# A change to a kernel

A Trainium2 kernel in raw Bass. Each change is traced through the code before it is run; then its result is given, and at the end why.

## The inputs

The reference program's inputs, by name, type and shape:

~~~text
L0_attn_a_x: float32 [8, 512, 128]
L0_attn_a_W_in: float32 [128, 256]
L0_attn_a_b_in: float32 [256]
L0_attn_a_W_gate: float32 [128, 256]
L0_attn_a_b_gate: float32 [256]
L0_attn_a_conv_w: float32 [256, 1, 4]
L0_attn_a_conv_b: float32 [256]
L0_attn_a_A_log: float32 [256, 16]
L0_attn_a_D_skip: float32 [256]
L0_attn_a_W_delta: float32 [256, 256]
L0_attn_a_b_delta: float32 [256]
L0_attn_a_W_B: float32 [256, 16]
L0_attn_a_W_C: float32 [256, 16]
L0_attn_a_W_out: float32 [256, 128]
L0_attn_a_b_out: float32 [128]
L0_attn_b_w_qkv: float32 [128, 384]
L0_attn_b_b_qkv: float32 [384]
L0_attn_b_w_out: float32 [128, 128]
L0_attn_b_b_out: float32 [128]
L0_ffn_wg: float32 [8, 128]
L0_ffn_bg: float32 [8]
L0_ffn_Wgate: float32 [8, 512, 128]
L0_ffn_Wup: float32 [8, 512, 128]
L0_ffn_Wdown: float32 [8, 128, 512]
~~~

## The kernel

This version passes the check below. Parts that the changes do not touch are left out, as marked.

~~~python
import concourse.bass as bass
from concourse import mybir
from contextlib import ExitStack
def hybrid_layer_kernel(nc, x, w_in, b_in, w_gate, b_gate, conv_w, conv_b, a_log, d_skip, w_delta,
                        b_delta, w_b, w_c, ssm_w_out, ssm_b_out, w_qkv, b_qkv, att_w_out, att_b_out,
                        router_w, router_b, ffn_gate, ffn_up, ffn_down, att_consts, moe_consts, out, stages=None):
    fp32 = mybir.dt.float32
    bf16 = mybir.dt.bfloat16
    ALU = mybir.AluOpType
    ACT = mybir.ActivationFunctionType
    AX = mybir.AxisListType
    if stages is None:
        stages = ("ssm", "moe", "att", "moe")
    B, L, D = x.shape
    P = 128
    T = B * L // P
    TB = L // P
# ... lines 18 to 24 left out
    HC = HID // P
    EPS = 1e-5
    TH = T // 2
    NB = (2 * P * TH + E * (P - 1)) // P
# ... lines 29 to 34 stand in the diff
    DECAYS = 4
    NH = 16
    DH = D // NH
    G = 4
    R = NH // G
    STRIDE, WINDOW = 32, 64
    KS_N = L // STRIDE
    BAND = P + 2 * WINDOW
    reach = [(WINDOW if t == 0 else 0, BAND - (WINDOW if t == TB - 1 else 0)) for t in range(TB)]
    TERMS_Q = (0, 0, 0, 1, 1, 2)
    TERMS_K = (0, 1, 2, 0, 1, 0)
    TR = len(TERMS_Q) * DH
    ctx = ExitStack()
    with ctx:
# ... lines 49 to 52 left out
        ts, ds = bass.ts, bass.ds
        bank = [ctx.enter_context(nc.psum_tensor(f"bank{i}", [P, 512], fp32)) for i in range(2)]
        score = [ctx.enter_context(nc.psum_tensor(f"score{i}", [P, 4, BAND], fp32)) for i in range(2)]
        bank += [score[i // 2][:, 2 * (i % 2):2 * (i % 2) + 2, :].rearrange("p a b -> p (a b)") for i in range(4)]
        bank += [ctx.enter_context(nc.psum_tensor(f"bank{i}", [P, 512], fp32)) for i in range(6, 8)]
        X = sb("X", [P, T, D])
        xnT = sb("xnT", [P, T * P])
        ident = sb("ident", [P, P])
        ones_row = sb("ones_row", [1, P])
        stats = sb("stats", [P, T, 6])
        mv = sb("mv", [P, T, 2])
        std = sb("std", [P, T])
        rstd = sb("rstd", [P, T])
        eps_col = sb("eps_col", [P, 1])
        zeros = sb("zeros", [P, D])
        xn = sb("xn", [P, 2, TB, D])
# ... lines 69 to 73 left out
        wd_sb = sb("wd_sb", [P, E, HC, D])
        scr = ExitStack()
        def tmp(name, shape, dt=fp32):
            return scr.enter_context(nc.sbuf_tensor(name, shape, dt))
# ... lines 78 to 81 left out
        w_out_sb = tmp("w_out_sb", [P, J, D])
        b_out_row = tmp("b_out_row", [1, D])
# ... lines 84 to 119 left out
        xna = tmp("xna", [P, T, D])
        logits = tmp("logits", [P, TH, E])
        lrank = tmp("lrank", [P, TH, E])
        rest = tmp("rest", [P, TH, E])
        one1 = tmp("one1", [P, TH, E])
# ... lines 125 to 131 stand in the diff
        n_blocks = tmp("n_blocks", [P, E])
        ends = tmp("ends", [P, E])
        starts = tmp("starts", [P, E])
# ... lines 135 to 141 stand in the diff
        expert = tmp("expert", [1, 2, WORDS], mybir.dt.int32)
        mc = tmp("mc", [P, 2 * P + E * TH + TH + NB + E + E])
        xg = tmp("xg", [P, 2, D])
        xgT = tmp("xgT", [P, 2, P])
        sg = tmp("sg", [P, 2, HID])
# ... lines 147 to 153 stand in the diff
            at += n
        before, ones_sq, keep, thresholds, counting, fall, ones_e = mc_parts
        scr.close()
        scr = ExitStack()
        xt = tmp("xt", [P, 2, L])
        wqkv_sb = tmp("wqkv_sb", [P, 3 * D])
        wo_sb = tmp("wo_sb", [P, G, D])
        bo_row = tmp("bo_row", [1, D])
        bqk_sb = tmp("bqk_sb", [P, 2])
        bv_all = tmp("bv_all", [P, NH, DH])
        bv_str = tmp("bv_str", [P, G, DH])
        consts_f = tmp("consts_f", [P, 2 * BAND + L + P])
        consts_b = tmp("consts_b", [P, 2 * BAND + L], bf16)
# ... lines 167 to 170 left out
        ks = tmp("ks", [P, 2, NH // 2, L], bf16)
        va = tmp("va", [P, 2, TB, NH, 32])
        vs_ = tmp("vs_", [P, 2, G, 32])
# ... lines 174 to 179 left out
        pt = tmp("pt", [P, 2, TB * BAND])
# ... lines 181 to 185 left out
        band_q = consts_b[:, 0:BAND]
        band_k = consts_b[:, BAND:2 * BAND]
        far_k = consts_b[:, 2 * BAND:]
        den_pick = consts_f[:, 2 * BAND + L:]
        sorted_x = [nc.dram_tensor(f"sorted_x{c}", (NB * P, D), fp32).ap() for c in range(2)]
        sorted_y = [nc.dram_tensor(f"sorted_y{c}", (NB * P, D), fp32).ap() for c in range(2)]
# ... lines 192 to 199 left out
        s_xt = sem("s_xt")
        s_xnT = sem("s_xnT")
# ... lines 202 to 249 left out
        s_ys = [sem(f"s_ys{p}") for p in range(2)]
        s_yg = [sem(f"s_yg{g}") for g in range(TB)]
        s_a1 = sem("s_a1")
        s_ad = sem("s_ad")
        s_out = sem("s_out")
        a_w = sem("a_w")
        a_cst = sem("a_cst")
        a_wo = sem("a_wo")
        a_xt = sem("a_xt")
# ... lines 259 to 264 left out
        a_v = sem("a_v")
        a_va = sem("a_va")
# ... lines 267 to 289 left out
        def _(sp):
            xv = x.rearrange("b (t p) d -> p (b t) d", p=P)
            for c in range(4):
                sp.dma_start(X[:, ts(c, T // 4), :], xv[:, ts(c, T // 4), :]).then_inc(s_x[c], 16)
            nc_allow = ctx.enter_context(nc.allow_non_contiguous_dma(reason="small per-channel vectors"))
            if "ssm" in stages:
# ... lines 296 to 307 left out
                for r in range(3):
                    loads.append((w_bc_sb[:, :, r, 0:NS], w_b.rearrange("(j p) n -> p j n", p=P)))
                    loads.append((w_bc_sb[:, :, r, NS:2 * NS], w_c.rearrange("(j p) n -> p j n", p=P)))
                assert len(loads) == 18
                for dst, src in loads:
                    sp.dma_start(dst, src).then_inc(s_w, 16)
            if "moe" in stages:
# ... lines 315 to 318 left out
                ]:
                    sp.dma_start(dst, src).then_inc(s_wf, 16)
                sp.wait_ge(s_cst, 3)
                for c in range(2):
                    sp.dma_start(sorted_x[c].rearrange("(n p) d -> p n d", p=P),
                                 zeros[:, None, :].to_broadcast([P, NB, D])).then_inc(s_z, 16)
            def moe_blocks(m, c):
                q = 2 * m + c
                sp.wait_ge(s_sc[c], 16 * 2 * TH * (m + 1))
                def load(j, p):
                    if not (isinstance(j, int) and j < 2):
                        sp.wait_ge(s_tx, q * NB + j - 1)
                    sp.dma_start(xg[:, p, :], sorted_x[c][ts(j, P), :]).then_inc(s_xl[p], 16)
                def store(j, p):
                    sp.wait_ge(s_yb, q * NB + j + 1)
                    sp.dma_start(sorted_y[c][ts(j, P), :], y_sb[:, p, :]).then_inc(s_ys[p], 16)
# ... lines 335 to 337 left out
                with sp.Fori(0, (NB - 3) // 2) as i:
# ... lines 339 to 343 left out
            def moe(k):
                m = stages[:k].count("moe")
                if k and stages[k - 1] == "ssm":
                    sp.wait_ge(s_res, B)
                elif k:
                    sp.wait_ge(a_res, B)
                sp.dma_start(mc[:, :], moe_consts).then_inc(s_mc, 16)
                if m == 0:
                    sp.dma_start(wd_sb[:, :, :, :], ffn_down).then_inc(s_wd, 16)
# ... lines 353 to 360 stand in the diff
                         (bqk_sb[:, :], b_qkv[0:2 * D].rearrange("(c p) -> p c", p=P)),
                         (bv_all[:, :, :], bv.rearrange("(a h d) -> a h d", a=1, h=NH).to_broadcast([P, NH, DH])),
                         (consts_f[:, :], att_consts)]
                for r in range(R):
                    loads.append((bv_str[ts(r, 32), :, :],
                                  bv.rearrange("(g r d) -> r g d", g=G, r=R)[r:r + 1].to_broadcast([32, G, DH])))
                for dst, src in loads:
                    sp.dma_start(dst, src).then_inc(a_w, 16)
                sp.wait_ge(a_cst, 1)
                for r in range(R):
                    sp.dma_start(wo_sb[32 * r:32 * r + DH, :, :],
                                 att_w_out.rearrange("(g r d) n -> r d g n", g=G, r=R)[r]).then_inc(a_wo, 16)
                def stack(b, p):
                    sp.wait_ge(a_sp, 2 * b + 2)
                    if not (isinstance(b, int) and b < 2):
                        sp.wait_ge(a_pv, NH * (b - 1))
                    sp.dma_start(qk_dram[p].rearrange("c t p n -> p c t n"), qk_p[:, :, :, :]).then_inc(a_st, 16)
                    sp.wait_ge(a_st, 16 * b + 16)
                    for c, (dst, terms) in enumerate(((qs, TERMS_Q), (ks, TERMS_K))):
                        for z in range(2):
                            for i, t in enumerate(terms):
                                src = qk_dram[p, c, t].rearrange("(m z d) n -> z d m n", z=2, d=DH)[z]
                                at = 64 * z + DH * i
                                sp.dma_start(dst[at:at + DH, p, :, :], src).then_inc(a_ld[p], 16)
                def stack_max(b, p):
                    sp.wait_ge(a_mp, 2 * b + 2)
                    for z in range(2):
                        for t in range(3):
                            at = 64 * z + TR + t
                            sp.dma_start(qs[at:at + 1, p, :, :], m_p[ts(z, NH // 2), t, :]).then_inc(a_ml[p], 16)
# ... lines 391 to 393 left out
                with sp.Fori(0, (B - 2) // 2) as i:
# ... lines 395 to 397 left out
            for k, stage in enumerate(stages):
                if stage == "moe":
                    moe(k)
                elif stage == "att":
                    attention(k)
            last = stages[-1]
            if last == "moe":
                sp.wait_ge(s_ad, T * stages.count("moe"))
            elif last == "ssm":
                sp.wait_ge(s_res, B)
            else:
                sp.wait_ge(a_res, B)
            ov = out.rearrange("b (t p) d -> p (b t) d", p=P)
            for c in range(4):
                sp.dma_start(ov[:, ts(c, T // 4), :], X[:, ts(c, T // 4), :]).then_inc(s_out, 16)
            sp.wait_ge(s_out, 64)
        @block.gpsimd
        def _(pool):
# ... lines 416 to 432 left out
            def ssm_split_bc(b, p, k):
# ... lines 434 to 436 left out
                elif k == 1:
# ... lines 438 to 446 left out
            def ssm_batch(b, p, last):
                for n in range(NS):
# ... lines 449 to 456 left out
                    if not last and n == 10:
                        ssm_split_bc(b + 1, 1 - p, 0)
                        ssm_split_bc(b + 1, 1 - p, 1)
                    if not last and n == 11:
                        ssm_split_bc(b + 1, 1 - p, 2)
                    if not last and n == 14:
                        ssm_u(b + 1, 1 - p)
            if "ssm" in stages:
# ... lines 465 to 468 left out
                with pool.Fori(0, (B - 2) // 2) as i:
# ... lines 470 to 472 left out
            def moe(m):
                for c in range(2):
# ... lines 475 to 477 left out
                    for t in range(TH):
                        for k in range(2):
                            nc.gpsimd.indirect_dma_start(
                                sorted_x[c], bass.IndirectOffsetOnAxis(ap=row[:, c, k, t:t + 1], axis=0),
                                xna[:, TH * c + t, :], None).then_inc(s_sc[c], 16)
                for c in range(2):
                    q = 2 * m + c
                    for p in range(2):
                        pool.wait_ge(s_ys[p], 16 * OF_PARITY[p] * (q + 1))
# ... lines 487 to 516 stand in the diff
                    pool.wait_ge(a_sa, 2 * b + 2)
                    pool.wait_ge(a_sp, 2 * b + 1)
                    nc.gpsimd.tensor_tensor(qk_p[:, :, 2, :], qk_r[:, :, :], qk_p[:, :, 1, :], ALU.subtract).then_inc(a_sp, 1)
                def att_split_max(b, p):
                    pool.wait_ge(a_ma, 3 * b + 2)
                    nc.gpsimd.tensor_tensor(m_r[:, :], m_f[:, :], m_p[:, 0, :], ALU.subtract).then_inc(a_mp, 1)
# ... lines 523 to 541 stand in the diff
        def _(act):
            def layer_norm(k):
                for c in range(2):
                    act.wait_ge(s_var, 2 * k + c + 1)
                    if k == 0 and c == 0:
                        act.wait_ge(s_cst, 2 if stages[0] == "ssm" else 7)
                    nc.scalar.activation(std[:, ts(c, TH)], mv[:, ts(c, TH), 1], ACT.Sqrt, bias=eps_col[:, :]).then_inc(s_std, 1)
                    for b in range(c * B // 2, (c + 1) * B // 2):
                        act.wait_ge(s_xt, B * k + b + 1)
                        nc.scalar.activation(xnT[:, ts(b, L)], bank[b % 2][:, :], ACT.Copy).then_inc(s_xnT, 1)
                    if stages[k] == "moe":
# ... lines 553 to 558 stand in the diff
                if k in (0, 1):
                    nc.scalar.activation(xz[:, p, k, PAD:], ps[:, :], ACT.Identity,
                                         bias=b_in_sb[:, k:k + 1]).then_inc(s_unita, 1)
                elif k in (2, 3):
# ... lines 563 to 566 left out
                elif k in (4, 5):
                    nc.scalar.activation(lin[:, J + k - 4, :], ps[:, :], ACT.Identity,
                                         bias=conv_b_sb[:, k - 4:k - 3]).then_inc(s_unita, 1)
                elif k == 6:
                    if not (isinstance(b, int) and b == 0):
                        act.wait_ge(s_bcs, 3 * b)
                    nc.scalar.activation(bc_f[:, :], ps[0:96, :], ACT.Copy).then_inc(s_unita, 1)
                    act.wait_ge(s_unita, 9 * b + 7)
                    nc.scalar.activation(bc3[:, p, :], bc_f[:, :], ACT.Copy).then_inc(s_bc, 1)
# ... lines 576 to 586 left out
            def ssm_soft(b, k):
# ... lines 588 to 590 left out
                elif k == 1:
# ... lines 592 to 603 left out
            def ssm_row_b(b, n):
# ... lines 605 to 607 left out
                nc.scalar.activation(b_sb[:, n % ROWS_B, :], bank_b[n % 2][:, :], ACT.Copy).then_inc(s_bcp, 1)
            def ssm_batch(b, p, first, last):
                if first:
                    ssm_row_b(b, 0)
                for n in range(NS):
                    if n + 1 < NS:
                        ssm_row_b(b, n + 1)
                    elif not last:
# ... lines 616 to 623 left out
                    if not last:
                        ssm_prepare(b + 1, 1 - p, n)
            def moe_blocks(m, c):
                base = (2 * m + c) * NB
                def tokens(j, p):
# ... lines 629 to 631 left out
                    nc.scalar.activation(xgT[:, p, :], bank[5][:, 0:P], ACT.Copy).then_inc(s_xgT, 1)
# ... lines 633 to 637 left out
                def turned(j, p):
# ... lines 639 to 641 left out
                    nc.scalar.activation(hidT[:, p, :, :], bank[4][:, :].rearrange("p (c n) -> p c n", c=HC),
                                         ACT.Copy).then_inc(s_ht, 1)
# ... lines 644 to 652 left out
                with act.Fori(1, NB // 2) as i:
# ... lines 654 to 657 left out
            def att_split(b, p):
                act.wait_ge(a_qf, b + 1)
                if not (isinstance(b, int) and b == 0):
                    act.wait_ge(a_st, 16 * b)
# ... lines 662 to 667 stand in the diff
                    act.wait_ge(a_ml[1 - p], 96 * (k + p))
                nc.scalar.activation(m_f[:, :], bank[0][0:NH, :], ACT.Copy).then_inc(a_ma, 1)
                act.wait_ge(a_ma, 3 * b + 1)
                nc.scalar.activation(m_p[:, 0, :], m_f[:, :], ACT.Copy).then_inc(a_ma, 1)
                act.wait_ge(a_mp, 2 * b + 1)
                nc.scalar.activation(m_p[:, 1, :], m_r[:, :], ACT.Copy).then_inc(a_ma, 1)
            def att_exps(b, p):
                def sums(g):
                    act.wait_ge(a_pv, NH * b + R * (g + 1))
                    if not (isinstance(b, int) and b == 0 and g < 2):
                        act.wait_ge(a_on, G * b + g - 1)
                    nc.scalar.activation(ots[:, g % 2, :], bank[6 + g % 2][:, :], ACT.Copy).then_inc(a_ot, 1)
                for h_ in range(NH):
                    g = h_ // R
                    if h_ % R == 0:
                        act.wait_ge(a_tf, G * b + g + 1)
                        if not (isinstance(b, int) and b == 0 and g < 2):
                            act.wait_ge(a_pv, NH * b + R * (g - 1))
                        nc.scalar.activation(pts[:, g % 2, :], bank[1][:, :], ACT.Exp).then_inc(a_ef, 1)
                    act.wait_ge(a_t, NH * b + h_ + 1)
                    if not (isinstance(b, int) and b == 0 and h_ < 2):
                        act.wait_ge(a_pv, NH * b + h_ - 1)
                    nc.scalar.activation(pt[:, h_ % 2, WINDOW:TB * BAND - WINDOW],
                                         score[h_ % 2][:, :, :].rearrange("p a b -> p (a b)")[:, WINDOW:TB * BAND - WINDOW],
                                         ACT.Exp).then_inc(a_e, 1)
                    if h_ >= R + 1 and (h_ - R - 1) % R == 0:
                        sums((h_ - R - 1) // R)
                sums(G - 1)
            for k, stage in enumerate(stages):
                layer_norm(k)
                if stage == "ssm":
# ... lines 699 to 706 left out
                    with act.Fori(0, (B - 2) // 2) as i:
                        ssm_batch(2 * i + 1, 1, False, False)
                        ssm_batch(2 * i + 2, 0, False, False)
                    ssm_batch(B - 1, 1, False, True)
                elif stage == "moe":
# ... lines 712 to 728 stand in the diff
            def layer_norm(k):
                if k == 0:
                    pe.wait_ge(s_cst, 3)
                moe = stages[k] == "moe"
                for b in range(B):
                    p = b % 2
                    pe.wait_ge(s_xn, B * k + b + 1)
                    if B * k + b >= 2:
                        pe.wait_ge(s_xnT, B * k + b - 1)
                    for t in range(TB):
                        src = xna[:, TB * b + t, :] if moe else xn[:, p, t, :]
                        mm = nc.tensor.transpose(bank[p][:, ts(t, P)], src, ident[:, :])
# ... lines 741 to 746 stand in the diff
                pe.wait_ge(s_wf, 16 * 4)
                if c:
                    pe.wait_ge(s_row, 2 * m + c)
                for t in range(TH):
                    mm = nc.tensor.matmul(bank[7][:, ts(t, E)], xnT[:, ts(TH * c + t, P)], rw_sb[:, :], start=True,
# ... lines 752 to 758 left out
            def ssm_unit(b, p, k, part=None):
# ... lines 760 to 762 left out
                elif k == 1:
                    if not (isinstance(b, int) and b == 0):
                        pe.wait_ge(s_unita, 9 * b)
                elif k == 7:
                    if not (isinstance(b, int) and b < 2):
                        pe.wait_ge(s_res, b - 1)
                elif not part:
                    pe.wait_ge(s_unita, 9 * b + (k - 1 if k < 6 else k if k == 6 else 7))
                ps = bank_pre[(k + (k > 5)) % 2]
                xs = xnT[:, ts(b, L)]
                if k < 4:
                    w = w_in_sb if k < 2 else w_gate_sb
                    mm = nc.tensor.matmul(ps[:, :], w[:, ts(k % 2, P)], xs, start=True, stop=True)
                elif k < 6:
# ... lines 777 to 781 left out
                else:
                    pe.wait_ge(s_silu, b + 1)
                    for c in range(J):
                        w = w_bc_sb[:, c, :, :] if k == 6 else w_delta_sb[:, c, ts(k - 7, P)]
# ... lines 786 to 810 left out
            def ssm_out(b, p, last):
                pe.wait_ge(s_gt, b + 1)
                if not last:
# ... lines 814 to 816 left out
                for t in range(TB):
                    nc.tensor.matmul(bank_pre[0][:, ts(t, P)], ones_row[:, :], b_out_row[:, :], start=True, stop=False,
                                     skip_group_check=True)
                    for j in range(J):
                        mm = nc.tensor.matmul(bank_pre[0][:, ts(t, P)], gated[:, j, ts(t, P)], w_out_sb[:, j, :],
                                              start=False, stop=(j == J - 1), skip_group_check=True)
                mm.then_inc(s_op, 1)
            def ssm_batch(b, p, first, last):
# ... lines 825 to 828 left out
                for n in range(NS):
                    if n + 1 < NS:
                        ssm_row_c(b, p, n + 1)
                    elif not last:
# ... lines 833 to 835 left out
                    elif not last:
# ... lines 837 to 839 left out
                    elif not first:
                        ssm_accumulate(b - 1, NS - 1, 1)
                    if not last:
# ... lines 843 to 845 left out
                if last:
                    ssm_accumulate(b, NS - 1, 1)
                    ssm_out(b, p, True)
            def moe_blocks(m, c):
                base = (2 * m + c) * NB
                def experts(i):
                    word = pe.value_load(expert[0:1, c, ds(i, 1)], min_val=0, max_val=E ** DIGITS - 1)
                    return [(word // E ** r) % E for r in range(DIGITS)]
                def tokens(j, p):
                    pe.wait_ge(s_xl[p], 16 * ((2 * m + c) * OF_PARITY[p] + 1) + (j - p) * 8)
# ... lines 856 to 858 left out
                def gate_up(w, out, done, e, p):
                    nc.tensor.matmul(out[:, None, :], xgT[:, p, :], w[:, ds(e, 1), :], start=True, stop=True).then_inc(done, 1)
                def hidden(j, p):
# ... lines 862 to 864 left out
                    for ch in range(HC):
                        mm = nc.tensor.transpose(bank[4][:, ts(ch, P)], hid[:, p, ts(ch, P)], ident[:, :])
# ... lines 867 to 904 left out
            def att_project(b, p):
                pe.wait_ge(a_xt, b + 1)
                if isinstance(b, int) and b == 1:
                    pe.wait_ge(a_qf, 1)
                elif not (isinstance(b, int) and b == 0):
                    pe.wait_ge(a_ot, G * (b - 1))
                for c in range(2):
                    mm = nc.tensor.matmul(bank[6 + c][:, :], wqkv_sb[:, ts(c, D)], xt[:, p, :], start=True, stop=True)
                mm.then_inc(a_qk, 1)
                if not (isinstance(b, int) and b == 0):
                    pe.wait_ge(a_mx, NH * b)
                for t in range(TB):
                    nc.tensor.matmul(bank[2][:, ts(t, P)], xt[:, p, ts(t, P)], wqkv_sb[:, 2 * D:], start=True, stop=True,
                                     skip_group_check=True)
                wv = wqkv_sb[:, 2 * D:].rearrange("p (g r d) -> p r g d", g=G, r=R)
                for r in range(R):
                    mm = nc.tensor.matmul(bank[4][32 * r:32 * r + KS_N, 0:G * DH], xt[:, p, 0:L:STRIDE], wv[:, r, :, :],
                                          start=True, stop=True)
                mm.then_inc(a_v, 1)
            def att_scores(b, p, k):
# ... lines 925 to 938 left out
                for qt in range(TB):
                    lo, hi = reach[qt]
                    for g in range(G):
# ... lines 942 to 947 left out
                        for c in range(2):
                            nc.tensor.matmul(sc[:, 2 * c:2 * c + 2, :], identb[:, :],
                                             band_q[:, None, :].to_broadcast([P, 2, BAND]), start=True, stop=False,
                                             skip_group_check=True)
                        for r in range(R):
                            z, m = r // 2, 2 * g + r % 2
                            k0 = P * qt - WINDOW
                            mm = nc.tensor.matmul(sc[:, r, lo:hi], qs[64 * z:64 * z + TR, p, m, ts(qt, P)],
                                                  ks[64 * z:64 * z + TR, p, m, k0 + lo:k0 + hi], start=False, stop=True,
                                                  skip_group_check=True)
                        mm.then_inc(a_s, 1)
            def att_max(b, p):
                pe.wait_ge(a_mn, b + 1)
                for qt in range(TB):
                    mm = nc.tensor.transpose(bank[0][0:NH, ts(qt, P)], mxn[:, qt, :, :].rearrange("p z m -> p (z m)"), ident[:, :])
                mm.then_inc(a_mt, 1)
            def att_heads(b, p, k, last):
                TM = TR + 3
                def far(g):
                    if g == 0:
                        pe.wait_ge(a_va, b + 1 if last else b + 2)
# ... lines 969 to 971 left out
                    for r in range(R):
                        h_ = R * g + r
                        at = 64 * (h_ % 2)
                        mm = nc.tensor.matmul(bank[1][32 * r:32 * r + KS_N, :], ks[at:at + TM, p, h_ // 2, 0:L:STRIDE],
                                              qs[at:at + TM, p, h_ // 2, :], start=False, stop=True, skip_group_check=True)
                    mm.then_inc(a_tf, 1)
                def near(h_):
# ... lines 979 to 983 left out
                    for c in range(2):
                        nc.tensor.matmul(sc[:, 2 * c:2 * c + 2, :], identb[:, :],
                                         band_k[:, None, :].to_broadcast([P, 2, BAND]), start=True, stop=False,
                                         skip_group_check=True)
                    at = 64 * (h_ % 2)
                    for kt in range(TB):
                        lo, hi = reach[kt]
                        q0 = P * kt - WINDOW
                        mm = nc.tensor.matmul(sc[:, kt, lo:hi], ks[at:at + TM, p, h_ // 2, ts(kt, P)],
# ... lines 993 to 995 left out
                def sums(h_):
                    g, r = h_ // R, h_ % R
# ... lines 998 to 1003 left out
                    for kt in range(TB):
                        lo, hi = reach[kt]
                        q0 = P * kt - WINDOW
                        nc.tensor.matmul(acc[ts(r, 32), q0 + lo:q0 + hi], va[:, p, kt, h_, :],
                                         pt[:, h_ % 2, BAND * kt + lo:BAND * kt + hi], start=(kt == 0), stop=False,
                                         skip_group_check=True)
                    nc.tensor.matmul(acc[ts(r, 32), :], vs_[ts(r, 32), p, g, :], pts[ts(r, 32), g % 2, :],
                                     start=False, stop=True, skip_group_check=True).then_inc(a_pv, 1)
                pe.wait_ge(a_ml[p], 96 * (k + 1))
                for h_ in range(NH):
                    if h_ % R == 0:
                        far(h_ // R)
# ... lines 1016 to 1018 left out
                    if h_ >= R + 2 and (h_ - R - 2) % R == 0:
                        att_spread(b, (h_ - R - 2) // R, last)
                sums(NH - 1)
            def att_spread(b, g, last):
# ... lines 1023 to 1025 left out
                elif g == 0:
                    pe.wait_ge(a_res, b)
                elif g == G - 1 and not last:
# ... lines 1029 to 1032 left out
            def att_out(b):
                pe.wait_ge(a_on, G * (b + 1))
                for t in range(TB):
                    nc.tensor.matmul(bank[0][:, ts(t, P)], ones_row[:, :], bo_row[:, :], start=True, stop=False,
                                     skip_group_check=True)
                    for g in range(G):
                        mm = nc.tensor.matmul(bank[0][:, ts(t, P)], otn[:, g, ts(t, P)], wo_sb[:, g, :], start=False,
                                              stop=(g == G - 1), skip_group_check=True)
                mm.then_inc(a_op, 1)
            def att_step(b, p, k, project=True):
                att_heads(b, p, k, False)
                att_scores(b + 1, 1 - p, k + p)
                att_max(b + 1, 1 - p)
                att_spread(b, G - 1, False)
                if project:
                    att_project(b + 2, p)
                att_out(b)
            for k, stage in enumerate(stages):
                layer_norm(k)
                if stage == "ssm":
                    pe.wait_ge(s_xnT, B * (k + 1))
# ... lines 1054 to 1059 left out
                    with pe.Fori(0, (B - 2) // 2) as i:
                        ssm_batch(2 * i + 1, 1, False, False)
                        ssm_batch(2 * i + 2, 0, False, False)
                    ssm_batch(B - 1, 1, False, True)
                elif stage == "moe":
# ... lines 1065 to 1075 stand in the diff
                    att_step(0, 0, 0)
                    with pe.Fori(0, (B - 4) // 2) as i:
                        att_step(2 * i + 1, 1, i)
                        att_step(2 * i + 2, 0, i + 1)
                    att_step(B - 3, 1, B // 2 - 2)
                    att_step(B - 2, 0, B // 2 - 1, False)
# ... lines 1082 to 1085 left out
        def _(dve):
            vec = nc.vector
            def layer_norm(k, c):
                moe = stages[k] == "moe"
                if k and stages[k - 1] == "ssm":
                    dve.wait_ge(s_res, B)
                elif k and stages[k - 1] == "moe":
                    dve.wait_ge(s_ad, T * stages[:k].count("moe") - (TH if c == 0 else 0))
                elif k:
                    dve.wait_ge(a_res, B)
                for t in range(TH * c, TH * (c + 1)):
                    if k == 0 and t % (T // 4) == 0:
                        dve.wait_ge(s_x[4 * t // T], 16)
                    vec.bn_stats(stats[:, t, :], X[:, t, :]).then_inc(s_lnst, 1)
                dve.wait_ge(s_lnst, T * k + TH * (c + 1))
                for t in range(TH * c, TH * (c + 1)):
                    vs = vec.bn_aggr(mv[:, t, :], stats[:, t, :])
                vs.then_inc(s_var, 1)
                dve.wait_ge(s_std, 2 * k + c + 1)
                vec.reciprocal(rstd[:, ts(c, TH)], std[:, ts(c, TH)]).then_inc(s_rstd, 1)
                dve.wait_ge(s_rstd, 2 * k + c + 1)
                for b in range(c * B // 2, (c + 1) * B // 2):
                    if B * k + b >= 2:
                        dve.wait_ge(s_xt, B * k + b - 1)
                    for t in range(TB):
                        g = b * TB + t
                        dst = xna[:, g, :] if moe else xn[:, b % 2, t, :]
                        vs = vec.tensor_scalar(dst, X[:, g, :], mv[:, g, 0:1], rstd[:, g:g + 1],
                                               ALU.subtract, ALU.mult)
                    vs.then_inc(s_xn, 1)
                if moe:
                    moe_route(stages[:k].count("moe"), c)
# ... lines 1118 to 1134 left out
            def ssm_finish(b, p):
                dve.wait_ge(s_y, NS * (b + 1))
                for j in range(J):
                    vs = vec.scalar_tensor_tensor(out=gated[:, j, :], in0=act_x[:, p, j, :], scalar=d_skip_sb[:, j:j + 1],
                                                  in1=bank_y[j][:, :], op0=ALU.mult, op1=ALU.add)
                vs.then_inc(s_yd, 1)
                dve.wait_ge(s_yd, b + 1)
                vec.tensor_tensor(gated[:, :, :], gated[:, :, :], gate[:, p, :, :], ALU.mult).then_inc(s_gt, 1)
            def ssm_residual(b):
                dve.wait_ge(s_op, b + 1)
                xs = X[:, ts(b, TB), :]
                vec.tensor_tensor(xs, xs, bank_pre[0][:, :].rearrange("p (t d) -> p t d", t=TB), ALU.add).then_inc(s_res, 1)
            def ssm_batch(b, p, first, last):
                for n in range(NS):
# ... lines 1149 to 1158 left out
                    elif not first:
# ... lines 1160 to 1164 left out
                    if not last and n == 13:
                        ssm_dt(b + 1, 1 - p)
                    if not last and n == 11:
                        ssm_parts(b + 1, 1 - p)
                if last:
# ... lines 1170 to 1172 left out
            def moe_route(m, c):
# ... lines 1174 to 1203 left out
                then(vec.reciprocal(pick_w[:, c, 0, :], top[:, 4, :]))
                vec.tensor_tensor(pick_w[:, c, 1, :], top[:, 3, :], pick_w[:, c, 0, :], ALU.mult)
# ... lines 1206 to 1221 left out
                vec.tensor_copy(row[:, c, :, :], row_f[:, :, :])
# ... lines 1223 to 1234 left out
            def moe_add(m, c, t, r):
                n = (2 * m + c) * TH // 2 + r
                for k in range(2):
                    if k:
# ... lines 1239 to 1245 stand in the diff
            def moe_blocks(m, c):
                q = 2 * m + c
                base = q * NB
# ... lines 1249 to 1254 left out
                def result(j, p):
                    dve.wait_ge(s_dn, base + j + 1)
                    if not (q == 0 and isinstance(j, int) and j < 2):
                        dve.wait_ge(s_ys[p], 16 * q * OF_PARITY[p] + (j - p) * 8)
# ... lines 1259 to 1266 left out
                with dve.Fori(0, pairs - adds) as i:
                    for p in range(2):
                        step(2 * i + 4 + p, p)
                if adds:
                    for g in range(TB):
                        dve.wait_ge(s_yg[g], 16 * 2 * TB * q)
                    with dve.Fori(0, adds) as i:
# ... lines 1274 to 1283 left out
            def att_inputs(b, p):
                dve.wait_ge(a_qk, b + 1)
                if not (isinstance(b, int) and b == 0):
                    dve.wait_ge(a_sp, 2 * b)
                vec.tensor_scalar(qk_f[:, 0, :], bank[6][:, :], bqk_sb[:, 0:1], DH ** -0.5, ALU.add, ALU.mult)
                vec.tensor_scalar(qk_f[:, 1, :], bank[7][:, :], bqk_sb[:, 1:2], None, ALU.add).then_inc(a_qf, 1)
                dve.wait_ge(a_v, b + 1)
                if not (isinstance(b, int) and b < 2):
                    dve.wait_ge(a_pv, NH * (b - 1))
                vec.tensor_tensor(va[:, p, :, :, 0:DH], bank[2][:, :].rearrange("p (t h d) -> p t h d", t=TB, h=NH),
                                  bv_all[:, None, :, :].to_broadcast([P, TB, NH, DH]), ALU.add)
                for r in range(R):
                    rows = slice(32 * r, 32 * r + KS_N)
                    vi = vec.tensor_tensor(vs_[rows, p, :, 0:DH], bank[4][rows, 0:G * DH].rearrange("p (g d) -> p g d", g=G),
                                           bv_str[rows, :, :], ALU.add)
                vi.then_inc(a_va, 1)
            def att_maxima(b):
                if not (isinstance(b, int) and b == 0):
                    dve.wait_ge(a_mn, b)
                for z in range(2):
                    dve.wait_ge(a_ss, 2 * b + z + 1)
                    vec.tensor_reduce(mxs[:, :, z, :], bank[z][:, :].rearrange("p (q m k) -> p q m k", q=TB, k=KS_N),
# ... lines 1306 to 1327 left out
            def att_residual(b):
                dve.wait_ge(a_op, b + 1)
                xs = X[:, ts(b, TB), :]
                vec.tensor_tensor(xs, xs, bank[0][:, :].rearrange("p (t d) -> p t d", t=TB), ALU.add).then_inc(a_res, 1)
            def att_step(b, p, inputs=True):
                for g in range(G - 1):
                    att_normalise(b, g)
                att_maxima(b + 1)
                att_normalise(b, G - 1)
# ... lines 1337 to 1343 stand in the diff
                    dve.wait_ge(s_w, 16 * 18)
                    dve.wait_ge(s_cst, 3)
                    for j in range(J):
# ... lines 1347 to 1351 left out
                    ssm_batch(0, 0, True, False)
                    with dve.Fori(0, (B - 2) // 2) as i:
                        ssm_batch(2 * i + 1, 1, False, False)
# ... lines 1355 to 1371 stand in the diff
                    with dve.Fori(0, (B - 4) // 2) as i:
                        att_step(2 * i + 1, 1)
                        att_step(2 * i + 2, 0)
                    att_step(B - 3, 1)
                    att_step(B - 2, 0, False)
                    for g in range(G):
# ... lines 1378 to 1384 stand in the diff
        "L0_attn_b_w_qkv", "L0_attn_b_b_qkv", "L0_attn_b_w_out", "L0_attn_b_b_out", "L0_ffn_wg", "L0_ffn_bg",
        "L0_ffn_Wgate", "L0_ffn_Wup", "L0_ffn_Wdown"]
def kernel(**inputs):
# ... lines 1388 to 1393 left out
    for name in _INS:
# ... lines 1395 to 1397 left out
        elif name == "L0_ffn_Wdown":
# ... lines 1399 to 1401 left out
        args.append(nc.dram_tensor(f"in_{name}_dram", a.shape, _mybir.dt.from_np(a.dtype), kind="ExternalInput").ap())
# ... lines 1403 to 1410 left out
    args.append(nc.dram_tensor("att_consts", consts.shape, _mybir.dt.float32, kind="ExternalInput").ap())
# ... lines 1412 to 1416 left out
    args.append(nc.dram_tensor("moe_consts", routing.shape, _mybir.dt.float32, kind="ExternalInput").ap())
    shape = inputs["L0_attn_a_x"].shape
    args.append(nc.dram_tensor("out_0_dram", shape, _mybir.dt.float32, kind="ExternalOutput").ap())
# ... lines 1420 to 1422 left out
~~~

## The check

Each version is built for the chip and then run in the instruction-level simulator with its race detector on. The run must end, and the outputs must be finite and agree with the reference within bounds. A version can fail by a data race, a semaphore race, a deadlock, NaN or inf, wrong values, a read of memory that it has not written, or a refusal by the build. The simulator fills memory that was never written with NaN and refuses most reads of bytes that still belong to an earlier tile.

## Change 1, to the kernel above

~~~diff
--- before.py
+++ after.py
@@ -29,6 +29,7 @@
     ROUTE_STEPS = 34
     DIGITS = 5
     WORDS = (NB - 3) // (DIGITS - 1) + 1
+    BESIDE = 7600
     OF_PARITY = ((NB + 1) // 2, NB // 2)
     ROWS_B = 4
     LEAD = 4
@@ -125,7 +126,6 @@
         one2 = tmp("one2", [P, TH, E])
         both = tmp("both", [P, TH, E])
         top = tmp("top", [P, 6, TH])
-        pick_w = tmp("pick_w", [P, 2, 2, TH])
         tot = tmp("tot", [P, E, TH])
         upto = tmp("upto", [P, E, TH])
         over = tmp("over", [P, E, TH])
@@ -135,7 +135,6 @@
         place = tmp("place", [P, E, TH])
         placed = tmp("placed", [P, 2, TH, E])
         row_f = tmp("row_f", [P, 2, TH])
-        row = tmp("row", [P, 2, 2, TH], mybir.dt.uint32)
         ended = tmp("ended", [1, NB, E])
         expert_f = tmp("expert_f", [1, 2 + NB])
         word = tmp("word", [1, WORDS])
@@ -147,7 +146,11 @@
         hid = tmp("hid", [P, 2, HID])
         hidT = tmp("hidT", [P, 2, HC, P])
         y_sb = tmp("y_sb", [P, 2, D])
-        yg = tmp("yg", [P, 2, 2, TH, D])
+        yg = [tmp("yg0", [P, 2, TH, D])]
+        beside = tmp("beside", [P, BESIDE])
+        yg.append(tmp("yg1", [P, 2, TH, D]))
+        pick_w = tmp("pick_w", [P, 2, 2, TH])
+        row = tmp("row", [P, 2, 2, TH], mybir.dt.uint32)
         mc_parts, at = [], 0
         for n in (P, P, E * TH, TH, NB, E, E):
             mc_parts.append(mc[:, at:at + n])
@@ -353,8 +356,9 @@
                 for c in range(2):
                     moe_blocks(m, c)
             def attention(k):
-                if k and stages[k - 1] == "moe":
-                    sp.wait_ge(s_ad, T)
+                if k:
+                    for p in range(2):
+                        sp.wait_ge(s_ys[p], 16 * OF_PARITY[p] * 2)
                 sp.wait_ge(s_cst, 7)
                 bv = b_qkv[2 * D:]
                 loads = [(wqkv_sb[:, :], w_qkv), (bo_row[:, :], att_b_out.rearrange("(a n) -> a n", a=1)),
@@ -487,30 +491,11 @@
                     for t in range(TH):
                         for k in range(2):
                             nc.gpsimd.indirect_dma_start(
-                                yg[:, c, k, t, :], None, sorted_y[c],
+                                yg[c][:, k, t, :], None, sorted_y[c],
                                 bass.IndirectOffsetOnAxis(ap=row[:, c, k, t:t + 1], axis=0)).then_inc(s_yg[t // TB], 16)
             if "moe" in stages and stages[0] != "att":
                 moe(0)
             if "att" in stages:
-                if stages[0] == "moe" or stages[:2] == ("ssm", "moe"):
-                    pool.wait_ge(s_ad, T)
-                nc.gpsimd.memset(wo_sb[:, :, :], 0.0).then_inc(a_cst, 1)
-                nc.gpsimd.memset(va[:, :, :, :, :], 0.0).then_inc(a_cst, 1)
-                nc.gpsimd.memset(vs_[:, :, :, :], 0.0).then_inc(a_cst, 1)
-                nc.gpsimd.memset(ks[:, :, :, :], 1.0).then_inc(a_cst, 1)
-                pool.wait_ge(a_cst, 4)
-                nc.gpsimd.memset(va[:, :, :, :, DH:DH + 1], 1.0).then_inc(a_cst, 1)
-                for r in range(R):
-                    nc.gpsimd.memset(vs_[32 * r:32 * r + KS_N, :, :, DH:DH + 1], 1.0).then_inc(a_cst, 1)
-                    pool.wait_ge(a_cst, 6 + r)
-                pool.wait_ge(a_w, 16 * 9)
-                nc.gpsimd.tensor_copy(consts_b[:, :], consts_f[:, 0:2 * BAND + L]).then_inc(a_cst, 1)
-                k_att = stages.index("att")
-                def att_xt(b, p):
-                    if not (isinstance(b, int) and b < 2):
-                        pool.wait_ge(a_v, b - 1)
-                    pool.wait_ge(s_xnT, B * (k_att + 1))
-                    nc.gpsimd.tensor_copy(xt[:, p, :], xnT[:, ts(b, L)]).then_inc(a_xt, 1)
                 def att_split(b, p):
                     pool.wait_ge(a_sa, 2 * b + 1)
                     nc.gpsimd.tensor_tensor(qk_r[:, :, :], qk_f[:, :, :], qk_p[:, :, 0, :], ALU.subtract).then_inc(a_sp, 1)
@@ -523,19 +508,14 @@
                     pool.wait_ge(a_ma, 3 * b + 3)
                     pool.wait_ge(a_mp, 2 * b + 1)
                     nc.gpsimd.tensor_tensor(m_p[:, 2, :], m_r[:, :], m_p[:, 1, :], ALU.subtract).then_inc(a_mp, 1)
-                def att_next(b, p, last=False):
+                def att_next(b, p):
                     att_split(b, p)
-                    if not last:
-                        att_xt(b + 1, 1 - p)
                     att_split_max(b, p)
-                att_xt(0, 0)
                 att_next(0, 0)
                 att_next(1, 1)
-                with pool.Fori(0, (B - 4) // 2) as i:
-                    att_next(2 * i + 2, 0)
-                    att_next(2 * i + 3, 1)
-                att_next(B - 2, 0)
-                att_next(B - 1, 1, True)
+                with pool.Fori(1, B // 2) as i:
+                    att_next(2 * i, 0)
+                    att_next(2 * i + 1, 1)
                 if stages[-1] == "moe":
                     moe(stages.count("moe") - 1)
         @block.scalar
@@ -553,6 +533,9 @@
                         q = 2 * stages[:k].count("moe") + c
                         act.wait_ge(s_df, q + 1)
                         nc.scalar.activation(top[:, 3, :], top[:, 2, :], ACT.Exp).then_inc(s_re, 1)
+                    elif stages[k] == "att" and c == 0:
+                        att_xt(0, 0)
+                        att_split(0, 0)
             def ssm_read(b, p, k):
                 act.wait_ge(s_unit, 9 * b + k + 1)
                 ps = bank_pre[(k + (k > 5)) % 2]
@@ -662,6 +645,11 @@
                 nc.scalar.activation(qk_p[:, :, 0, :], qk_f[:, :, :], ACT.Copy).then_inc(a_sa, 1)
                 act.wait_ge(a_sp, 2 * b + 1)
                 nc.scalar.activation(qk_p[:, :, 1, :], qk_r[:, :, :], ACT.Copy).then_inc(a_sa, 1)
+            def att_xt(b, p):
+                if not (isinstance(b, int) and b < 2):
+                    act.wait_ge(a_v, b - 1)
+                act.wait_ge(s_xnT, B * stages.index("att") + b + 1)
+                nc.scalar.activation(xt[:, p, :], xnT[:, ts(b, L)], ACT.Copy).then_inc(a_xt, 1)
             def att_split_max(b, p, k):
                 act.wait_ge(a_mt, b + 1)
                 if not (isinstance(b, int) and b == 0):
@@ -712,17 +700,22 @@
                     for c in range(2):
                         moe_blocks(stages[:k].count("moe"), c)
                 else:
-                    att_split(0, 0)
+                    att_xt(1, 1)
                     att_split_max(0, 0, 0)
                     att_split(1, 1)
-                    att_exps(0, 0)
-                    att_split_max(1, 1, 0)
-                    with act.Fori(0, (B - 2) // 2) as i:
-                        for p in range(2):
-                            b = 2 * i + 1 + p
-                            att_split(b + 1, p)
-                            att_exps(b, 1 - p)
-                            att_split_max(b + 1, p, i + 1)
+                    def att_step(b, p, i, more=True):
+                        att_exps(b, p)
+                        if more:
+                            att_xt(b + 2, p)
+                        att_split_max(b + 1, 1 - p, i)
+                        if more:
+                            att_split(b + 2, p)
+                    att_step(0, 0, 0)
+                    with act.Fori(0, (B - 4) // 2) as i:
+                        att_step(2 * i + 1, 1, i + 1)
+                        att_step(2 * i + 2, 0, i + 1)
+                    att_step(B - 3, 1, B // 2 - 1)
+                    att_step(B - 2, 0, B // 2 - 1, False)
                     att_exps(B - 1, 1)
         @block.tensor
         def _(pe):
@@ -741,6 +734,10 @@
                     mm.then_inc(s_xt, 1)
                     if moe and b % (B // 2) == B // 2 - 1:
                         moe_route(k, 2 * b // B)
+                    elif stages[k] == "att" and b == B // 2 - 1:
+                        pe.wait_ge(a_w, 16 * 9)
+                        pe.wait_ge(a_cst, 10)
+                        att_project(0, 0)
             def moe_route(k, c):
                 m = stages[:k].count("moe")
                 pe.wait_ge(s_xnT, B * k + (c + 1) * B // 2)
@@ -1065,11 +1062,9 @@
                     for c in range(2):
                         moe_blocks(stages[:k].count("moe"), c)
                 else:
-                    pe.wait_ge(a_w, 16 * 9)
                     pe.wait_ge(a_wo, 16 * R)
-                    pe.wait_ge(a_cst, 10)
                     pe.wait_ge(s_cst, 7)
-                    att_project(0, 0)
+                    pe.wait_ge(s_xnT, B * (k + 1))
                     att_scores(0, 0, 0)
                     att_max(0, 0)
                     att_project(1, 1)
@@ -1239,7 +1234,7 @@
                         dve.wait_ge(s_a1, n + 1)
                     for g in range(2):
                         xs = X[:, ds(TH * c + t + g, 1), :]
-                        vs = vec.scalar_tensor_tensor(out=xs, in0=yg[:, c, k, ds(t + g, 1), :],
+                        vs = vec.scalar_tensor_tensor(out=xs, in0=yg[c][:, k, ds(t + g, 1), :],
                                                       scalar=pick_w[:, c, k, ds(t + g, 1)], in1=xs,
                                                       op0=ALU.mult, op1=ALU.add)
                     vs.then_inc(s_ad if k else s_a1, 2 if k else 1)
@@ -1337,7 +1332,27 @@
                 if inputs:
                     att_inputs(b + 2, p)
                 att_residual(b)
-            layer_norm(0, 0)
+            def att_begin():
+                if stages[0] != "att":
+                    for p in range(2):
+                        dve.wait_ge(s_ys[p], 16 * OF_PARITY[p] * 2)
+                vec.memset(wo_sb[:, :, :], 0.0).then_inc(a_cst, 1)
+                vec.memset(va[:, :, :, :, :], 0.0).then_inc(a_cst, 1)
+                vec.memset(vs_[:, :, :, :], 0.0).then_inc(a_cst, 1)
+                vec.memset(ks[:, :, :, :], 1.0).then_inc(a_cst, 1)
+                dve.wait_ge(a_cst, 4)
+                vec.memset(va[:, :, :, :, DH:DH + 1], 1.0).then_inc(a_cst, 1)
+                for r in range(R):
+                    vec.memset(vs_[32 * r:32 * r + KS_N, :, :, DH:DH + 1], 1.0).then_inc(a_cst, 1)
+                dve.wait_ge(a_w, 16 * 9)
+                vec.tensor_copy(consts_b[:, :], consts_f[:, 0:2 * BAND + L]).then_inc(a_cst, 1)
+                dve.wait_ge(a_cst, 10)
+                att_inputs(0, 0)
+            def begin(k):
+                layer_norm(k, 0)
+                if stages[k] == "att":
+                    att_begin()
+            begin(0)
             for k, stage in enumerate(stages):
                 layer_norm(k, 1)
                 if stage == "ssm":
@@ -1355,17 +1370,14 @@
                         ssm_batch(2 * i + 2, 0, False, False)
                     ssm_batch(B - 1, 1, False, True)
                     if k + 1 < len(stages):
-                        layer_norm(k + 1, 0)
+                        begin(k + 1)
                 elif stage == "moe":
                     for c in range(2):
                         moe_blocks(stages[:k].count("moe"), c)
                     if k + 1 < len(stages):
-                        layer_norm(k + 1, 0)
+                        begin(k + 1)
                     moe_finish(stages[:k].count("moe"))
                 else:
-                    dve.wait_ge(a_w, 16 * 9)
-                    dve.wait_ge(a_cst, 10)
-                    att_inputs(0, 0)
                     att_maxima(0)
                     att_inputs(1, 1)
                     att_step(0, 0)
@@ -1378,7 +1390,7 @@
                         att_normalise(B - 1, g)
                     att_residual(B - 1)
                     if k + 1 < len(stages):
-                        layer_norm(k + 1, 0)
+                        begin(k + 1)
 _INS = ["L0_attn_a_x", "L0_attn_a_W_in", "L0_attn_a_b_in", "L0_attn_a_W_gate", "L0_attn_a_b_gate",
         "L0_attn_a_conv_w", "L0_attn_a_conv_b", "L0_attn_a_A_log", "L0_attn_a_D_skip", "L0_attn_a_W_delta",
         "L0_attn_a_b_delta", "L0_attn_a_W_B", "L0_attn_a_W_C", "L0_attn_a_W_out", "L0_attn_a_b_out",
~~~

### Trace

**1. Hunks in order.**
- `BESIDE = 7600` added.
- `pick_w` and `row` leave their old places in the scratch.
- `yg` splits into `yg0` and `yg1`, with the spacer `beside` between them; `pick_w` and `row` follow `yg1`.
- SP `attention`: the wait `s_ad >= T` becomes `s_ys[p] >= 32*OF_PARITY[p]`.
- Pool: the gather target is `yg[c]`; the memsets, the `consts_b` copy, `att_xt` and the waits on `s_ad`, `a_cst`, `a_w` are removed; the loop becomes `Fori(1, B//2)`.
- ACT `layer_norm`: `att_xt(0,0)` and `att_split(0,0)` run after half c = 0.
- ACT gains `att_xt`, waiting on `a_v` and `s_xnT`.
- ACT attention order is rewritten as `att_step`.
- PE `layer_norm`: `att_project(0,0)` runs at `b == B//2-1`, after `a_w` and `a_cst`.
- PE attention start gains `s_xnT >= B*(k+1)`.
- DVE `moe_add` reads `yg[c]`.
- DVE gains `att_begin` and `begin`, which touch `wo_sb`, `va`, `vs_`, `ks`, `consts_b`, `a_cst`; the old opening waits are removed.

**2. Sizes.** A bank holds `TB*P` = 512, so L = 512, TB = 4, D = 128. The hand runs take B = 8 as an assumed value: T = 32, TH = 16, attention at k = 2.

**3. Does the attention scratch overwrite live moe data?** The attention scratch is allocated after `scr.close()`, so it can share bytes with the moe scratch. SP loads now begin once `s_ys` counts all stores of both halves. DVE's `moe_finish` still reads `yg[1]` and `pick_w`, and Pool's gathers read `row`; these three now sit behind `beside`, 30,400 bytes. `yg0` lies before the spacer. Half 0's adds wait `s_yg[g] >= 16*2*TB*q` inside `moe_blocks(m,1)`, whose `result` feeds `y_sb` to the stores. Lines 1259 to 1283 hide the order of adds and last results. The sizes of `qs`, `qk_p` and the ssm tiles are left out, so neither the overlap nor the space total can be formed.

**4. Pool's removed waits.** `s_ad >= T` leaves Pool. Its first attention write, `qk_r`, waits `a_sa >= 1`, behind ACT's `a_qf` wait, behind DVE's `att_begin`. `att_begin` follows `layer_norm(2,0)`, which waits `s_ad >= T - TH` = 16, so half 0's adds are complete. The new loop runs b = 2..7 after 0 and 1, the same eight batches as before.

**5. `a_cst` count.** Four memsets give 4, the `va` ones column 5, four `vs_` memsets 9, the copy 10. This matches `pe.wait_ge(a_cst, 10)`. `dve.wait_ge(a_cst, 4)` orders the zero fills before the ones columns. The four `vs_` memsets write disjoint partitions 0, 32, 64, 96. SP's `a_cst >= 1` names the `wo_sb` memset, first in DVE's queue, which the Trainium skill's PSUM page calls strict FIFO. All operands are SBUF; the fp32 to bf16 copy is legal on DVE.

**6. Deadlock around the early projection?** DVE `layer_norm(2,0)` produces `s_xn` 17..20. PE transposes b = 0..3 and ACT copies them, `s_xnT` 17..20. ACT `att_xt(0,0)` waits `s_xnT >= 17`, its own earlier increment. DVE `att_begin` needs `a_w >= 144` from SP, which needs only `s_ys` and `s_cst`. PE then passes `a_w`, `a_cst`, `a_xt >= 1` and raises `a_qk`, `a_v`. DVE `att_inputs(0,0)` raises `a_qf`; ACT `att_split(0,0)` and Pool trade `a_sa` and `a_sp`. DVE goes on to `moe_finish` and `layer_norm(2,1)`. No cycle forms.

**7. Banks 6, 7, 2, 4 in the early projection.** PE writes them after `a_cst >= 10`, and DVE raised that after `s_ys` counted every store, so the moe readers feeding those stores are done. ACT's `turned` reads bank 4 before the down matmul of its block. The layer norm uses banks 0 and 1 only, which leaves these four free.

**8. Banks 0 and 1 at attention start.** `att_scores(0,0,0)` and `att_max` reuse them; the new `s_xnT >= 24` puts them after ACT's last copy out.

**9. `xt` slots.** `att_xt(b,p)` for b ≥ 2 waits `a_v >= b-1`, raised by the last matmul of `att_project(b-2)`, the last reader of slot p. The TensorE page of the Trainium skill says matmuls end in program order. The read wait `s_xnT >= 16+b+1` covers column block b. `att_project(1,1)` waits `a_xt >= 2`, given by `att_xt(1,1)` at ACT's attention start.

**10. ACT order against PE, step 0.** PE: heads(0), scores(1), max(1), spread(0,3), project(2), out(0). ACT: split_max(0), split(1), exps(0), xt(2), split_max(1), split(2). xt(2) needs `a_v >= 1`, already met. split_max(1) needs `a_mt >= 2` from max(1). split(2) needs `a_qf >= 3`, from project(2), which needs `a_xt >= 3` and `a_ot >= 4`; both precede it in ACT's order. It also needs `a_st >= 32`: SP `stack(1)` needs `a_sp >= 4`, reached through split(1). scores(1) needs `stack(1)`, so split(1) before exps(0) serves it. Lines 391 to 397 hide SP's order. The old ACT order had split(b+2) directly after split_max(b+1) too; only xt is inserted, and its waits are met earlier.

**11. Indices, all trips.** `att_split_max` waits `a_ml[1-p] >= 96*(k+p)`. Old values: b = 1 (p 1, k 0), 2 (0, 1), 3 (1, 1), 4 (0, 2), 7 (1, 3). New calls:
- `att_step(0,0,0)`: b = 1, p 1, k 0.
- Trip i = 0: b = 2 (0, 1), b = 3 (1, 1).
- Trip i = 1: b = 4 (0, 2), b = 5 (1, 2).
- `att_step(5,1,3)`: b = 6 (0, 3), with xt(7,1) and split(7,1).
- `att_step(6,0,3,False)`: b = 7 (1, 3).

Every value agrees. xt runs for 0..7, split for 0..7, exps for 0..7. With b a loop register, `b+2 >= 3`, so the `a_v` wait is always meant.

**12. DVE's removed opening waits.** `a_w >= 144` and `a_cst >= 10` now stand inside `att_begin`, ahead of `att_inputs(0,0)`, which reads `bqk_sb`, `bv_all`, `bv_str` and writes over the zeroed `va` and `vs_`. `att_maxima(0)` follows later on the same engine.

**13. `xnT` in moe half 1 against `layer_norm(2,0)`.** That overlap is unchanged. ACT's write of `xt[:,0]` into the shared scratch comes after its own `moe_blocks` but holds no direct `s_ys` wait. It follows `s_var`, which DVE raises after all its `result` calls and `s_ad >= 16`. `xt` is first in the scratch, 4 KiB, while `y_sb`, whose last store may still be in flight, is allocated after `xna` (16 KiB at T = 32). `xna`'s readers, the scatters and transposes, finished before half 1's blocks ran.

**14. Weighing.** The counts agree, and no cycle or shared bank appears in the printed lines. The riskiest new accesses are SP's early loads and DVE's memsets into the shared scratch. `wait_ge(s_ys[p], 16 * OF_PARITY[p] * 2)` closes them against the block buffers, and `beside` holds `yg1`, `pick_w`, `row` further back. Ranked residual risks, none shown by a printed line: an overlap with `yg0` or `yg1` (data race), then lack of SBUF space from the 30,400 added bytes. The forecast is a pass.

Verdict before the run: it passes the check (chance of passing: 62 in 100).

### Result

The version passed the check.

## Why change 1 passed

A near version failed with a data race:

~~~text
PsumBankConflict: PSUM bank conflict (core 0): PE WRITE(bank0) and the earlier Activation READ(bank0) both use PSUM bank 0, partitions 0-31, and nothing orders them: the earlier instruction is Activation instruction #766 and engine PE is only synchronized with Activation instructions through #765.
Prior Instruction I-2918 : ACT Activation wait:S[s_xt]>=23 out=[dt.float32@xnT_set+3072:[[4096, 128], [1, 512]]] in=[dt.float32@bank0_set:[[512, 128], [1, 512]], 0, 1, 0] func=ActivationFunctionType.Copy  update:S[s_xnT]++1
[cut]
~~~

From that version to this one:

~~~diff
--- before.py
+++ after.py
@@ -1065,4 +1065,5 @@
                     pe.wait_ge(a_wo, 16 * R)
                     pe.wait_ge(s_cst, 7)
+                    pe.wait_ge(s_xnT, B * (k + 1))
                     att_scores(0, 0, 0)
                     att_max(0, 0)
~~~

The tightest place is PSUM banks 0 and 1 at the start of attention. ACT's `layer_norm` copies each batch out of `bank[b % 2]` and raises `s_xnT`. PE's attention then writes those banks again; a printed writer is the transpose in `att_max` into `bank[0][0:NH, ts(qt, P)]`.

Before the change, `att_project(0, 0)` stood first and waited `a_xt >= 1`, which Pool raised only after `pool.wait_ge(s_xnT, B * (k_att + 1))`. That chain protected the banks. The change removes it: the projection moves into the layer norm, and ACT's `att_xt` waits only for `s_xnT >= B*k + b + 1`. The added `pe.wait_ge(s_xnT, B * (k + 1))` restores the order, 24 with B = 8, k = 2.

Without that line the near version fails. I-2918 waits `s_xt >= 23`, which is b = 6, the last copy out of bank 0 (`xnT_set+3072` = 6 × 512). It is Activation #766, while PE is synchronized only through #765. The message is cut before it names the PE instruction; it is likely the first bank 0 write in `att_scores(0, 0, 0)`.

The rule comes from the Trainium skill, "PSUM — Partial Sum Buffer", and the message applies it: two engines on one bank × quadrant need a semaphore between them. The chip was not run.

The trace in hindsight. The forecast was right. Step 8 decided it: it named banks 0 and 1 and the wait `s_xnT >= 24`, the line whose absence gives the near version's conflict. It did not name the removed chain through Pool's `att_xt`, and step 14 ranked the scratch overlap as riskiest instead. Step 2 assumed B = 8; the message's `s_xt >= 23` with offset 3072 fits it. Steps 3, 7, 10 and 13 rested on left-out lines, as did step 8 for the banks of `att_scores`. The pass settles, for the build and the simulator only, the doubts about SBUF space and about overlap with `yg0` or `yg1`.

To carry over. When a block moves to another engine or earlier in a queue, list the waits that reached other engines through it, here `s_xnT` through `a_xt`. Check that each PSUM bank's next writer still waits for its last reader.
